# A change to a kernel

A Trainium2 kernel in Tile. Each change is traced through the code before it is run; then its result is given, and at the end why.

## The inputs

The reference program's inputs, by name, type and shape:

~~~text
x: float32 [32, 128, 512]
ctx_2048: float32 [32, 128, 512]
mask_Bx1xSxS2_ff0: float32 [32, 1, 128, 128]
L0_xattn_Wq: float32 [512, 512]
L0_xattn_bq: float32 [512]
L0_xattn_Wk: float32 [512, 128]
L0_xattn_bk: float32 [128]
L0_xattn_Wv: float32 [512, 128]
L0_xattn_bv: float32 [128]
L0_xattn_Wo: float32 [512, 512]
L0_xattn_bo: float32 [512]
L0_xattn_gamma: float32 [512]
L0_xattn_beta: float32 [512]
L1_xattn_ln1_w: float32 [512]
L1_xattn_ln1_b: float32 [512]
L1_xattn_ln2_w: float32 [512]
L1_xattn_ln2_b: float32 [512]
L1_xattn_maa_x: float32 [512]
L1_xattn_maa_w1: float32 [512, 160]
L1_xattn_maa_w2: float32 [5, 32, 512]
L1_xattn_maa_stack: float32 [5, 512]
L1_xattn_time_decay: float32 [512]
L1_xattn_decay_w1: float32 [512, 64]
L1_xattn_decay_w2: float32 [64, 512]
L1_xattn_faaaa: float32 [32, 16]
L1_xattn_Wr: float32 [512, 512]
L1_xattn_Wk: float32 [512, 512]
L1_xattn_Wv: float32 [512, 512]
L1_xattn_Wg: float32 [512, 512]
L1_xattn_Wo: float32 [512, 512]
L1_xattn_gn_w: float32 [512]
L1_xattn_gn_b: float32 [512]
L1_xattn_ffn_maa_k: float32 [512]
L1_xattn_ffn_maa_r: float32 [512]
L1_xattn_ffn_Wk: float32 [512, 512]
L1_xattn_ffn_Wr: float32 [512, 512]
L1_xattn_ffn_Wv: float32 [512, 512]
~~~

## The kernel

This version passes the check below. Parts that the changes do not touch are left out, as marked.

~~~python
from contextlib import ExitStack
from functools import partial
import concourse.bass as bass
import concourse.tile as tile
from concourse import mybir
from concourse._compat import with_exitstack
F32 = mybir.dt.float32
AF = mybir.ActivationFunctionType
ALU = mybir.AluOpType
AX = mybir.AxisListType
P = 128
B = 32
T = 128
E = 512
KC = E // P
G = 2
N = G * T
NG = B // G
S = 16
HC = P // S
DQ = 4
(BQ, LN1W, LN1B, LN2W, LN2B, MAAX, MS0, MS1, MS2, MS3, MS4, TD, U, GNW, GNB, FMK, FMR) = range(17)
NV = 17
@with_exitstack
def xattn_rwkv_kernel(
    ctx: ExitStack,
    tc: tile.TileContext,
    x: bass.AP,
    ctxT: bass.AP,
    prev: bass.AP,
    s0: bass.AP,
    mask: bass.AP,
    Wq: bass.AP,
    Wk: bass.AP,
    Wv: bass.AP,
    Wo0: bass.AP,
    bk: bass.AP,
    bv: bass.AP,
    rows: bass.AP,
    cols: bass.AP,
    maa_w1: bass.AP,
    maa_w2: bass.AP,
    decay_w1: bass.AP,
    decay_w2: bass.AP,
    WrT: bass.AP,
    WkT: bass.AP,
    WvT: bass.AP,
    WgT: bass.AP,
    WoT: bass.AP,
    fWkT: bass.AP,
    fWrT: bass.AP,
    fWvT: bass.AP,
    consts: bass.AP,
    evens: bass.AP,
    out: bass.AP,
):
    nc = tc.nc
    PSUM = bass.MemoryType.PSUM
    cp = ctx.enter_context(tc.tile_pool(name="cp", bufs=1))
    dram = ctx.enter_context(tc.tile_pool(name="dram", bufs=1, space=bass.MemoryType.DRAM))
    ident_t = cp.tile([P, P], F32, name="ident")
    col = cp.tile([P, NV, KC], F32, name="col")
    eps = cp.tile([P, 2], F32, name="eps")
    prevT = cp.tile([P, KC, B, 2], F32, name="prevT")
    nc.sync.dma_start(ident_t, consts[:, 35, :])
# ... lines 66 to 71 stand in the diff
        eng.dma_start(t, w.rearrange("(c p) m -> p c m", p=P))
        return t
    x1d = [dram.tile([T, E], F32, name=f"x1d_{b}") for b in range(B)]
    def layer_norm(pool, src, name, which):
        st = pool.tile([P, nc.vector.BN_STATS_DIM], F32, tag="ln_st", name=f"st_{name}")
        mv = pool.tile([P, nc.vector.BN_AGGR_DIM], F32, tag="ln_mv", name=f"mv_{name}")
        sd = pool.tile([P, 2], F32, tag="ln_sd", name=f"sd_{name}")
        nc.vector.bn_stats(st, src)
        nc.vector.bn_aggr(mv, st)
        nc.scalar.activation(sd[:, 0:1], mv[:, 1:2], AF.Sqrt, bias=eps[:, which : which + 1])
        nc.vector.reciprocal(sd[:, 1:2], sd[:, 0:1])
        z = pool.tile([P, E], F32, tag="z", name=f"z_{name}")
        nc.vector.tensor_scalar(z, src, mv[:, 0:1], sd[:, 1:2], ALU.subtract, ALU.mult)
        return z
    with ExitStack() as sa:
        wa = sa.enter_context(tc.tile_pool(name="wa", bufs=1))
        p1 = sa.enter_context(tc.tile_pool(name="a1", bufs=1))
        p2 = sa.enter_context(tc.tile_pool(name="a2", bufs=2))
        p3 = sa.enter_context(tc.tile_pool(name="a3", bufs=3))
        p4 = sa.enter_context(tc.tile_pool(name="a4", bufs=4))
        ps_sc = sa.enter_context(tc.tile_pool(name="ps_sc", bufs=2, space=PSUM))
        ps_tr = sa.enter_context(tc.tile_pool(name="ps_tr", bufs=2, space=PSUM))
        ps_g = sa.enter_context(tc.tile_pool(name="ps_g", bufs=2, space=PSUM))
        def load_group(gr):
            xs, ms = [], []
            c_sb = p2.tile([P, KC, G, T], F32, tag="ctxT", name=f"ctxT_{gr}")
            for b in range(G):
                x_sb = p4.tile([T, E], F32, tag="x", name=f"x_{gr}_{b}")
                nc.sync.dma_start(x_sb, x[gr * G + b])
                xs.append(x_sb)
                nc.sync.dma_start(
                    c_sb[:, :, b, :], ctxT[gr * G + b].rearrange("(c p) s -> p c s", p=P)
                )
                m_sb = p4.tile([T, T], F32, tag="mask", name=f"mask_{gr}_{b}")
                nc.sync.dma_start(m_sb, mask[gr * G + b])
                ms.append(m_sb)
            return xs, c_sb, ms
        nxt = load_group(0)
        wq = load_w(Wq, E, "wq", wa, nc.scalar)
        wk = load_w(Wk, P, "wk", wa, nc.sync)
        wv = load_w(Wv, P, "wv", wa, nc.sync)
        wo = load_w(Wo0, E, "wo", wa, nc.scalar)
        bk_sb = wa.tile([P, 1], F32, name="bk_sb")
        nc.sync.dma_start(bk_sb, bk)
        ev = wa.tile([P, 2], F32, name="ev")
        nc.sync.dma_start(ev, evens)
        bv_bc = wa.tile([P, P], F32, name="bv_bc")
        nc.sync.dma_start(bv_bc, bv.broadcast_to([P, P]))
        row_bc = wa.tile([P, 3, E], F32, name="row_bc")
        for i in range(3):
            nc.sync.dma_start(row_bc[:, i, :], rows[i : i + 1, :].broadcast_to([P, E]))
        prev_sb = wa.tile([2 * B, E], F32, name="prev_sb")
        nc.sync.dma_start(prev_sb, prev)
        for c in range(KC):
            pt = ps_g.tile([P, E], F32, tag="g", name=f"pprev_{c}")
            nc.tensor.transpose(pt[:, : 2 * B], prev_sb[:, c * P : (c + 1) * P], ident[: 2 * B, : 2 * B])
            nc.vector.tensor_copy(prevT[:, c].rearrange("p b r -> p (b r)"), pt[:, : 2 * B])
        for gr in range(NG):
            xs, c_sb, ms = nxt
            if gr + 1 < NG:
                nxt = load_group(gr + 1)
            xT = p2.tile([P, KC, G, T], F32, tag="xT", name=f"xT_{gr}")
            for b in range(G):
                pt = ps_tr.tile([P, KC, T], F32, tag="tr", name=f"pxT_{gr}_{b}")
                for c in range(KC):
                    nc.tensor.transpose(pt[:, c, :], xs[b][:, c * P : (c + 1) * P], ident)
                nc.scalar.copy(xT[:, :, b, :], pt)
            qT = p2.tile([P, 4, G, T], F32, tag="qT", name=f"qT_{gr}")
            for g in range(4):
                pq = ps_g.tile([P, E], F32, tag="g", name=f"pq_{gr}_{g}")
                for c in range(KC):
                    nc.tensor.matmul(
                        pq[:, :N],
                        wq[:, c, g * P : (g + 1) * P],
                        xT[:, c].rearrange("p b t -> p (b t)"),
                        start=(c == 0),
                        stop=(c == KC - 1),
                    )
                nc.vector.tensor_scalar(
                    qT[:, g].rearrange("p b t -> p (b t)"), pq[:, :N], col[:, BQ, g : g + 1], 0.25, ALU.add, ALU.mult
# ... lines 152 to 154 left out
            for c in range(KC):
                nc.tensor.matmul(
                    pk[:, :N],
# ... lines 158 to 162 left out
            for eo in range(2):
                nc.vector.tensor_scalar(
                    kT[:, :, eo, :],
                    pk[:, :N].rearrange("p (b t) -> p b t", b=G),
                    bk_sb,
                    ev[:, eo : eo + 1],
                    ALU.add,
                    ALU.mult,
                )
            v_sb = p2.tile([T, G, P], F32, tag="v", name=f"v_{gr}")
            for b in range(G):
                pv = ps_g.tile([P, E], F32, tag="g", name=f"pv_{gr}_{b}")
                for c in range(KC):
                    nc.tensor.matmul(
                        pv[:, :P], c_sb[:, c, b, :], wv[:, c, :], start=(c == 0), stop=(c == KC - 1)
                    )
                nc.vector.tensor_add(v_sb[:, b, :], pv[:, :P], bv_bc)
            def weigh(b, o_sb, j, n, pr, rs):
                pT = p2.tile([T, 8, T], F32, tag="pT", name=f"pT_{n}")
                for hh in range(2):
                    pt = ps_tr.tile([P, KC, T], F32, tag="tr", name=f"ppT_{n}_{hh}")
                    for i in range(4):
                        nc.tensor.transpose(pt[:, i, :], pr[:, 4 * hh + i, :], ident)
                    nc.vector.tensor_copy(pT[:, 4 * hh : 4 * hh + 4, :], pt)
                po = ps_g.tile([P, E], F32, tag="g", name=f"po_{n}")
                for h in range(8):
                    kv = 2 * j + h % 2
                    nc.tensor.matmul(
                        po[:, h * S : (h + 1) * S],
                        pT[:, h, :],
                        v_sb[:, b, kv * S : (kv + 1) * S],
                        start=True,
                        stop=True,
                    )
                nc.vector.tensor_tensor(
                    o_sb[:, :, j],
                    po[:, :P].rearrange("p (g e d) -> p g e d", g=4, e=2),
                    rs.rearrange("p (g e) -> p g e", g=4).unsqueeze(3).broadcast_to([T, 4, 2, S]),
                    ALU.mult,
                )
            for b in range(G):
                o_sb = p2.tile([T, 4, 4, 2, S], F32, tag="o", name=f"o_{gr}_{b}")
                units = []
                for j in range(4):
                    n = f"{gr}_{b}_{j}"
                    sc = ps_sc.tile([T, 4, 2, T], F32, tag="sc", name=f"psc_{n}")
                    for g in range(4):
                        nc.tensor.matmul(
                            sc[:, g].rearrange("p e s -> p (e s)"),
                            qT[32 * j : 32 * j + 32, g, b, :],
                            kT[32 * j : 32 * j + 32, b].rearrange("p e s -> p (e s)"),
                            start=True,
                            stop=True,
                        )
                    pr = p3.tile([T, 8, T], F32, tag="pr", name=f"pr_{n}")
                    nc.vector.tensor_tensor(
                        pr,
                        sc.rearrange("p g e s -> p (g e) s"),
                        ms[b].unsqueeze(1).broadcast_to([T, 8, T]),
                        ALU.add,
                    )
                    mx = p3.tile([T, 8], F32, tag="mx", name=f"mx_{n}")
                    nc.vector.tensor_reduce(mx, pr, AX.X, ALU.max)
                    nmx = p3.tile([T, 8], F32, tag="nmx", name=f"nmx_{n}")
                    nc.vector.tensor_scalar_mul(nmx, mx, -1.0)
                    sm = p3.tile([T, 8], F32, tag="sm", name=f"sm_{n}")
                    for h in range(8):
                        nc.scalar.activation(
                            pr[:, h, :], pr[:, h, :], AF.Exp, bias=nmx[:, h : h + 1], accum_out=sm[:, h : h + 1]
                        )
                    rs = p3.tile([T, 8], F32, tag="rs", name=f"rs_{n}")
                    nc.vector.reciprocal(rs, sm)
                    units.append((j, n, pr, rs))
                    if j > 0:
                        weigh(b, o_sb, *units[j - 1])
                weigh(b, o_sb, *units[3])
                n = f"{gr}_{b}"
                oT = p2.tile([P, KC, T], F32, tag="oT", name=f"oT_{n}")
                pt = ps_tr.tile([P, KC, T], F32, tag="tr", name=f"poT_{n}")
                for g in range(4):
                    nc.tensor.transpose(pt[:, g, :], o_sb[:, g].rearrange("p j e d -> p (j e d)"), ident)
                nc.scalar.copy(oT, pt)
                pw = ps_g.tile([P, E], F32, tag="g", name=f"pw_{n}")
                for g in range(4):
                    nc.tensor.matmul(pw, oT[:, g, :], wo[:, g, :], start=(g == 0), stop=(g == 3))
                xb = p2.tile([T, E], F32, tag="xb", name=f"xb_{n}")
                nc.gpsimd.tensor_add(xb, xs[b], row_bc[:, 0, :])
                nc.vector.tensor_add(xb, pw, xb)
                z = layer_norm(p2, xb, f"a_{n}", 0)
                nc.gpsimd.tensor_mul(z, z, row_bc[:, 1, :])
                nc.gpsimd.tensor_add(z, z, row_bc[:, 2, :])
                nc.sync.dma_start(x1d[gr * G + b], z)
            if gr == 0:
# ... lines 256 to 266 stand in the diff
                for d in range(S):
                    nc.scalar.dma_start(
                        wo1[d * HC : (d + 1) * HC], WoT.rearrange("(c h d) m -> d h c m", h=HC, d=S)[d]
                    )
                wv1 = cp.tile([P, KC, E], F32, name="wv1")
                wg1 = cp.tile([P, KC, E], F32, name="wg1")
                for src, dst, n in ((WvT, wv1, "v"), (WgT, wg1, "g")):
                    for half in range(2):
                        tmp = p2.tile([P, 2, E], F32, tag="wtmp", name=f"wtmp_{n}{half}")
                        nc.scalar.dma_start(
                            tmp, src.rearrange("(c p) m -> p c m", p=P)[:, 2 * half : 2 * half + 2, :]
                        )
                        for c in range(2):
                            nc.gpsimd.tensor_copy(
                                dst[:, 2 * half + c].rearrange("p (c d h) -> p c d h", d=S, h=HC),
                                tmp[:, c].rearrange("p (c h d) -> p c d h", h=HC, d=S),
                            )
# ... lines 284 to 289 stand in the diff
                for d in range(S):
                    at = slice(d * HC, (d + 1) * HC)
                    by_d = consts.rearrange("(h d) n m -> d h n m", d=S)[d]
                    nc.scalar.dma_start(take[at], by_d[:, d // 4 * 4 : d // 4 * 4 + 4, :])
                    nc.scalar.dma_start(rows3[at], by_d[:, 32:35, :])
                    nc.scalar.dma_start(
                        gcol[at], cols.rearrange("(h d) v c -> d h v c", d=S)[d][:, GNW : GNB + 1, :]
                    )
                same_t = p1.tile([P, P], F32, name="same")
                nc.scalar.dma_start(same_t, consts[:, 33, :])
                heads8 = same_t.rearrange("p (h d) -> p h d", d=S)[:, :, 0]
                give = cp.tile([P, DQ, DQ, HC], F32, name="give")
                nc.vector.memset(give, 0.0)
                for dd in range(DQ):
                    nc.vector.tensor_copy(give[:, dd, dd, :], heads8)
                share = cp.tile([P, S, HC], F32, name="share")
                nc.vector.tensor_copy(share, heads8.unsqueeze(1).broadcast_to([P, S, HC]))
                centre = cp.tile([P, S, HC], F32, name="centre")
                nc.vector.tensor_copy(centre, rows3[:, 0].rearrange("p (h d) -> p d h", d=S))
                mean = cp.tile([P, 32], F32, name="mean")
                nc.vector.memset(mean, 0.0)
                nc.vector.tensor_copy(mean[:, 0:HC], rows3[:, 2].rearrange("p (h d) -> p h d", d=S)[:, :, 0])
                back_n = p1.tile([P, P], F32, name="back_n")
                nc.vector.memset(back_n, 0.0)
                for c in range(KC):
                    nc.scalar.dma_start(
                        back_n[32 * c : 32 * c + HC], consts.rearrange("(h d) n m -> d h n m", d=S)[0][:, 33, :]
                    )
                back = cp.tile([P, S, HC], F32, name="back")
                nc.vector.tensor_copy(back, back_n.rearrange("p (h d) -> p d h", d=S))
    q1 = ctx.enter_context(tc.tile_pool(name="b1", bufs=1))
# ... lines 321 to 331 stand in the diff
        vx.append(q1.tile([P, KC, G, T + 1], F32, name=f"vx{i}"))
        w4s.append(q1.tile([P, DQ, G, T], F32, name=f"w4{i}"))
# ... lines 334 to 354 stand in the diff
            pt = ps.tile([P, E], F32, tag="g", name=f"pxn{which}_{gr}_{c}")
            for b in range(G):
                nc.tensor.transpose(pt[:, b * T : (b + 1) * T], zs[b][:, c * P : (c + 1) * P], ident)
            nc.scalar.activation(
                xn[:, c, :, 1:],
                pt[:, :N].rearrange("p (b t) -> p b t", b=G),
                AF.Identity,
                bias=col[:, bcol, c : c + 1],
                scale=col[:, wcol, c : c + 1],
            )
        sx = q2.tile([P, KC, G, T], F32, tag="sx", name=f"sx{which}_{gr}")
        nc.vector.tensor_sub(
            sx.rearrange("p c b t -> p (c b) t"),
            xn[:, :, :, 0:T].rearrange("p c b t -> p (c b) t"),
# ... lines 369 to 399 stand in the diff
            for kc in range(KC):
# ... lines 401 to 443 stand in the diff
            for c2 in range(0, KC, 2):
                pps = {}
                for i in ids:
                    pps[i] = ps.tile([P, E], F32, tag="g", name=f"px5_{gr}_{i}_{c2}")
# ... lines 448 to 500 stand in the diff
            ruk = q2.tile([P, G, T], F32, tag="ruk", name=f"ruk_{n}")
            nc.vector.scalar_tensor_tensor(ruk, r, col[:, U, c : c + 1], k[:, :, 1:], ALU.mult, ALU.mult)
# ... lines 503 to 578 stand in the diff
    c = np.zeros((P, 36, P), np.float32)
    for d in range(S):
        c[:, d, :] = head * (at[:, None] == d)
        c[:, 16 + d, :] = head * ((at[None, :] == d) - 1.0 / S)
    c[:, 32, :] = np.eye(P) - head / S
    c[:, 33, :] = head
    c[:, 34, :] = head / S
    c[:, 35, :] = np.eye(P)
    even = (np.arange(P) // S) % 2 == 0
    return c, np.stack([even, ~even], 1).astype(np.float32)
def kernel(**inputs):
    import numpy as np
    import concourse.bacc as bacc
    from concourse.bass_utils import run_bass_kernel_spmd
    i = {k: np.asarray(v) for k, v in inputs.items()}
    ctx_ = i["ctx_2048"]
    a0 = {k[len("L0_xattn_") :]: v for k, v in i.items() if k.startswith("L0_xattn_")}
    a1 = {k[len("L1_xattn_") :]: v for k, v in i.items() if k.startswith("L1_xattn_")}
    def by_g(w):
        return w.reshape(w.shape[:-1] + (8, 4, S)).swapaxes(-3, -2).reshape(w.shape)
    vectors = [by_g(a0["bq"]), a1["ln1_w"], a1["ln1_b"], a1["ln2_w"], a1["ln2_b"], a1["maa_x"]]
    vectors += list(a1["maa_stack"])
    vectors += [a1["time_decay"], a1["faaaa"].reshape(E), a1["gn_w"], a1["gn_b"], a1["ffn_maa_k"], a1["ffn_maa_r"]]
    consts, evens = _constants(np)
    arrays = {
        "x": i["x"],
        "ctxT": ctx_.transpose(0, 2, 1),
        "prev": ctx_[:, 0:2].reshape(2 * B, E),
        "s0": ctx_[:, 2 : 2 + S],
        "mask": i["mask_Bx1xSxS2_ff0"].reshape(B, T, T),
        "Wq": by_g(a0["Wq"]),
        "Wk": a0["Wk"],
        "Wv": a0["Wv"],
        "Wo0": by_g(a0["Wo"].T).T,
        "bk": a0["bk"].reshape(P, 1),
        "bv": a0["bv"].reshape(1, P),
        "rows": np.stack([a0["bo"], a0["gamma"], a0["beta"]]),
        "cols": np.stack(vectors).reshape(NV, KC, P).transpose(2, 0, 1),
        "maa_w1": a1["maa_w1"],
        "maa_w2": a1["maa_w2"].reshape(160, E),
        "decay_w1": a1["decay_w1"],
        "decay_w2": a1["decay_w2"],
        "WrT": a1["Wr"].T,
        "WkT": a1["Wk"].T,
        "WvT": a1["Wv"].T,
        "WgT": a1["Wg"].T,
        "WoT": a1["Wo"].T,
        "fWkT": a1["ffn_Wk"].T,
        "fWrT": a1["ffn_Wr"].T,
        "fWvT": a1["ffn_Wv"].T,
        "consts": consts,
        "evens": evens,
    }
    nc = bacc.Bacc("TRN2", target_bir_lowering=False, num_devices=1)
    sent, args = {}, []
    for name, a in arrays.items():
        a = np.ascontiguousarray(a)
        sent[f"in_{name}_dram"] = a
        args.append(
            nc.dram_tensor(f"in_{name}_dram", a.shape, mybir.dt.from_np(a.dtype), kind="ExternalInput").ap()
        )
    args.append(nc.dram_tensor("out_0_dram", (B, T, E), F32, kind="ExternalOutput").ap())
    with tile.TileContext(nc) as tc:
        xattn_rwkv_kernel(tc, *args)
    r = run_bass_kernel_spmd(nc, [sent], core_ids=[0])
    return r.results[0]["out_0_dram"]
~~~

## The check

Each version is built for the chip and then run in the instruction-level simulator with its race detector on. The run must end, and the outputs must be finite and agree with the reference within bounds. A version can fail by a data race, a semaphore race, a deadlock, NaN or inf, wrong values, a read of memory that it has not written, or a refusal by the build. The simulator fills memory that was never written with NaN and refuses most reads of bytes that still belong to an earlier tile. Tile gives a tile its slot at its first write; tiles of one tag take their slots in the order in which the code first writes them, while other ready work may be reordered; a deadlock over slots is found when the kernel is built.

## Change 1, to the kernel above

~~~diff
--- before.py
+++ after.py
@@ -66,6 +66,8 @@
     nc.sync.dma_start(col, cols)
     nc.vector.memset(eps[:, 0:1], 1e-6)
     nc.vector.memset(eps[:, 1:2], 1e-5)
+    less = cp.tile([P, 1], F32, name="less")
+    nc.gpsimd.memset(less, -0.5)
     ident = ident_t
     def load_w(w, width, name, pool, eng):
         t = pool.tile([P, KC, width], F32, name=name)
@@ -256,11 +258,10 @@
                 w1 = load_w(maa_w1, 160, "w1", cp, nc.scalar)
                 w2 = cp.tile([P, E], F32, name="w2")
                 nc.scalar.dma_start(w2, maa_w2[0:P, :])
-                w2b = cp.tile([32, E], F32, name="w2b")
-                nc.scalar.dma_start(w2b, maa_w2[P:160, :])
                 wd1 = load_w(decay_w1, 64, "wd1", cp, nc.scalar)
-                wd2 = cp.tile([64, E], F32, name="wd2")
-                nc.scalar.dma_start(wd2, decay_w2)
+                wd2 = cp.tile([96, E], F32, name="wd2")
+                nc.scalar.dma_start(wd2[0:64], decay_w2)
+                nc.scalar.dma_start(wd2[64:96], maa_w2[P:160, :])
                 wk1 = load_w(WkT, E, "wk1", cp, nc.scalar)
                 wr1 = load_w(WrT, E, "wr1", cp, nc.scalar)
                 wo1 = cp.tile([P, KC, E], F32, name="wo1")
@@ -284,6 +285,9 @@
                 fk = load_w(fWkT, E, "fk", cp, nc.scalar)
                 fr = load_w(fWrT, E, "fr", cp, nc.scalar)
                 fv = load_w(fWvT, E, "fv", cp, nc.scalar)
+                for w in (wo1, fv):
+                    for c in range(KC):
+                        nc.gpsimd.tensor_scalar_mul(w[:, c], w[:, c], 0.5)
                 take = cp.tile([P, DQ, P], F32, name="take")
                 rows3 = p1.tile([P, 3, P], F32, name="rows3")
                 gcol = cp.tile([P, 2, KC], F32, name="gcol")
@@ -321,11 +325,16 @@
     q2 = ctx.enter_context(tc.tile_pool(name="b2", bufs=2))
     q3 = ctx.enter_context(tc.tile_pool(name="b3", bufs=3))
     q4 = ctx.enter_context(tc.tile_pool(name="b4", bufs=4))
-    ps_vb = ctx.enter_context(tc.tile_pool(name="ps_vb", bufs=2, space=PSUM))
+    q6 = ctx.enter_context(tc.tile_pool(name="b6", bufs=6))
+    ps_vb = ctx.enter_context(tc.tile_pool(name="ps_vb", bufs=3, space=PSUM))
     ps_acc = ctx.enter_context(tc.tile_pool(name="ps_acc", bufs=1, space=PSUM))
-    ps = ctx.enter_context(tc.tile_pool(name="ps", bufs=3, space=PSUM))
+    ps = ctx.enter_context(tc.tile_pool(name="ps", bufs=4, space=PSUM))
     def mat(t):
         return t.rearrange("p d h -> p (d h)")
+    def flat(t):
+        return t.rearrange("p b t -> p (b t)")
+    def whole(t):
+        return t.rearrange("p c b t -> p (c b t)")
     kx, vx, w4s = [], [], []
     for i in range(2):
         kx.append(q1.tile([P, KC, G, T + 1], F32, name=f"kx{i}"))
@@ -334,21 +343,35 @@
         nc.gpsimd.memset(kx[i], 0.0)
         nc.gpsimd.memset(vx[i], 0.0)
         nc.gpsimd.memset(w4s[i], 0.0)
+    class Group:
+        pass
     def load1(gr):
-        x1 = []
+        g = Group()
+        g.gr = gr
+        g.x1 = []
         for b in range(G):
-            t = q4.tile([T, E], F32, tag="x1", name=f"x1_{gr}_{b}")
+            t = q6.tile([T, E], F32, tag="x1", name=f"x1_{gr}_{b}")
             nc.sync.dma_start(t, x1d[gr * G + b])
-            x1.append(t)
-        st = q2.tile([P, G, KC, S], F32, tag="s0", name=f"s0_{gr}")
+            g.x1.append(t)
+        g.st = q3.tile([P, G, KC, S], F32, tag="s0", name=f"s0_{gr}")
         for b in range(G):
             nc.sync.dma_start(
-                st[:, b],
+                g.st[:, b],
                 s0[gr * G + b].rearrange("r e -> (r e)").rearrange("(c p d) -> p c d", c=KC, d=S),
             )
-        return x1, st
-    def shifted(x1, gr, which, wcol, bcol, row):
-        zs = [layer_norm(q2, x1[b], f"{which}_{gr}_{b}", 1) for b in range(G)]
+        return g
+    def norm(src, name):
+        st = q2.tile([P, nc.vector.BN_STATS_DIM], F32, tag="ln_st", name=f"st_{name}")
+        mv = q2.tile([P, nc.vector.BN_AGGR_DIM], F32, tag="ln_mv", name=f"mv_{name}")
+        sd = q2.tile([P, 2], F32, tag="ln_sd", name=f"sd_{name}")
+        nc.vector.bn_stats(st, src)
+        nc.vector.bn_aggr(mv, st)
+        nc.vector.tensor_scalar_add(sd[:, 0:1], mv[:, 1:2], 1e-5)
+        nc.gpsimd.tensor_tensor(sd[:, 1:2], sd[:, 0:1], less[:, 0:1], ALU.pow)
+        z = q4.tile([P, E], F32, tag="z", name=f"z_{name}")
+        nc.vector.tensor_scalar(z, src, mv[:, 0:1], sd[:, 1:2], ALU.subtract, ALU.mult)
+        return z
+    def shift(zs, gr, which, wcol, bcol, row):
         xn = q2.tile([P, KC, G, T + 1], F32, tag="xn", name=f"xn{which}_{gr}")
         nc.scalar.copy(xn[:, :, :, 0], prevT[:, :, gr * G : (gr + 1) * G, row])
         for c in range(KC):
@@ -369,31 +392,20 @@
             xn[:, :, :, 1 : T + 1].rearrange("p c b t -> p (c b) t"),
         )
         return xn, sx
-    def mixed(xn, sx, vec, name):
-        t = q3.tile([P, KC, G, T], F32, tag="x5", name=name)
+    def mixed(xn, sx, vec, pool, tag, name):
+        t = pool.tile([P, KC, G, T], F32, tag=tag, name=name)
         for c in range(KC):
             nc.vector.scalar_tensor_tensor(
                 t[:, c], sx[:, c], col[:, vec, c : c + 1], xn[:, c, :, 1:], ALU.mult, ALU.add
             )
         return t
-    def project(w, src, m0, m, name):
+    def project(w, src, m0, m, name, to=0):
         pp = ps.tile([P, E], F32, tag="g", name=name)
         for c in range(KC):
             nc.tensor.matmul(
-                pp[:m, :N],
-                w[:, c, m0 : m0 + m],
-                src[:, c].rearrange("p b t -> p (b t)"),
-                start=(c == 0),
-                stop=(c == KC - 1),
+                pp[to : to + m, :N], w[:, c, m0 : m0 + m], flat(src[:, c]), start=(c == 0), stop=(c == KC - 1)
             )
-        return pp[:m, :N]
-    def by_token(src, b, w, name):
-        pp = ps.tile([P, E], F32, tag="g", name=name)
-        for c in range(KC):
-            nc.tensor.matmul(pp, src[:, c, b, :], w[:, c, :], start=(c == 0), stop=(c == KC - 1))
-        return pp
-    def flat(t):
-        return t.rearrange("p b t -> p (b t)")
+        return pp[to : to + m, :N]
     def project2(w, src, c, name):
         pp = ps.tile([P, E], F32, tag="g", name=name)
         for i in range(2):
@@ -401,43 +413,29 @@
                 nc.tensor.matmul(
                     pp[:, i * N : (i + 1) * N],
                     w[:, kc, (c + i) * P : (c + i + 1) * P],
-                    src[:, kc].rearrange("p b t -> p (b t)"),
+                    flat(src[:, kc]),
                     start=(kc == 0),
                     stop=(kc == KC - 1),
                 )
         return pp
-    def ds_of(q):
-        return [(2 * (q % 2) + j, 2 * (q // 2) + i) for j in range(2) for i in range(2)]
-    def read_out(q, a, acc):
-        for k in (0, 2, 1, 3):
-            j, dd = ds_of(q)[k]
-            nc.tensor.matmul(
-                acc[32 * j : 32 * j + 32, :N],
-                give[:, dd].rearrange("p e h -> p (e h)"),
-                flat(a[:, k]),
-                start=(dd == 0),
-                stop=(dd == DQ - 1),
-            )
-    def put_out(n, c, acc, own, att, sq):
-        raw = q2.tile([P, G, T], F32, tag="raw", name=f"raw_{n}")
-        nc.vector.tensor_add(flat(raw), acc[:, :N], flat(own))
-        pc = ps.tile([P, E], F32, tag="g", name=f"pc_{n}")
-        nc.tensor.matmul(pc[:, :N], mat(centre), flat(raw), start=True, stop=True)
-        nc.scalar.activation(flat(att[:, c]), pc[:, :N], AF.Copy, scale=gcol[:, 0, c : c + 1])
-        nc.scalar.activation(flat(sq[:, c]), pc[:, :N], AF.Square)
-    late = []
-    nxt = load1(0)
-    for gr in range(NG):
-        x1, st = nxt
-        if gr + 1 < NG:
-            nxt = load1(gr + 1)
-        xn, sx = shifted(x1, gr, "t", LN1W, LN1B, 1)
-        xx = mixed(xn, sx, MAAX, f"xx_{gr}")
-        h0 = q2.tile([P, N], F32, tag="h0", name=f"h0_{gr}")
-        nc.scalar.activation(h0, project(w1, xx, 0, P, f"ph0_{gr}"), AF.Tanh)
-        h1 = q2.tile([32, N], F32, tag="h1", name=f"h1_{gr}")
-        nc.scalar.activation(h1, project(w1, xx, P, 32, f"ph1_{gr}"), AF.Tanh)
-        def x5s(ids):
+    def by_token(src, b, w, name):
+        pp = ps.tile([P, E], F32, tag="g", name=name)
+        for c in range(KC):
+            nc.tensor.matmul(pp, src[:, c, b, :], w[:, c, :], start=(c == 0), stop=(c == KC - 1))
+        return pp
+    def front(g):
+        gr = g.gr
+        def norms():
+            g.zs = [norm(g.x1[b], f"t_{gr}_{b}") for b in range(G)]
+        def turn():
+            g.xn, g.sx = shift(g.zs, gr, "t", LN1W, LN1B, 1)
+            g.xx = mixed(g.xn, g.sx, MAAX, q3, "x5", f"xx_{gr}")
+        def hidden():
+            g.h0 = q1.tile([P, N], F32, tag="h0", name=f"h0_{gr}")
+            nc.scalar.activation(g.h0, project(w1, g.xx, 0, P, f"ph0_{gr}"), AF.Tanh)
+            g.hd = q1.tile([96, N], F32, tag="hd", name=f"hd_{gr}")
+            nc.scalar.activation(g.hd[64:96], project(w1, g.xx, P, 32, f"ph1_{gr}", 64), AF.Tanh)
+        def x5s(*ids):
             ts = {}
             for i in ids:
                 ts[i] = q3.tile([P, KC, G, T], F32, tag="x5", name=f"x5_{gr}_{i}")
@@ -448,53 +446,154 @@
                 for c in (c2, c2 + 1):
                     at = slice((c - c2) * N, (c - c2 + 1) * N)
                     for i in ids:
-                        lo = 32 * (i % 4)
-                        hi, wi = (h0, w2) if i < 4 else (h1, w2b)
+                        lo, hi, wi = (32 * i, g.h0, w2) if i < 4 else (64, g.hd, wd2)
                         nc.tensor.matmul(
-                            pps[i][:, at], wi[lo : lo + 32, c * P : (c + 1) * P], hi[lo : lo + 32, :], start=True, stop=True
+                            pps[i][:, at],
+                            wi[lo : lo + 32, c * P : (c + 1) * P],
+                            hi[lo : lo + 32, :],
+                            start=True,
+                            stop=True,
                         )
                 for i in ids:
                     for c in (c2, c2 + 1):
                         at = slice((c - c2) * N, (c - c2 + 1) * N)
                         nc.vector.scalar_tensor_tensor(
-                            flat(ts[i][:, c]), pps[i][:, at], col[:, MS0 + i, c : c + 1], flat(sx[:, c]), ALU.add, ALU.mult
+                            flat(ts[i][:, c]),
+                            pps[i][:, at],
+                            col[:, MS0 + i, c : c + 1],
+                            flat(g.sx[:, c]),
+                            ALU.add,
+                            ALU.mult,
                         )
             for i in ids:
                 tf = ts[i].rearrange("p c b t -> p (c b) t")
-                nc.gpsimd.tensor_add(tf, tf, xn[:, :, :, 1:].rearrange("p c b t -> p (c b) t"))
+                nc.gpsimd.tensor_add(tf, tf, g.xn[:, :, :, 1:].rearrange("p c b t -> p (c b) t"))
             return [ts[i] for i in ids]
-        xw, xk5 = x5s((1, 0))
-        dd1 = q2.tile([64, N], F32, tag="dd", name=f"dd_{gr}")
-        nc.scalar.activation(dd1, project(wd1, xw, 0, 64, f"pdd_{gr}"), AF.Tanh)
-        ew = q2.tile([P, KC, G, T], F32, tag="ew", name=f"ew_{gr}")
-        for c in range(KC):
-            pp = ps.tile([P, E], F32, tag="g", name=f"pew_{gr}_{c}")
-            nc.tensor.matmul(pp[:, :N], wd2[:, c * P : (c + 1) * P], dd1, start=True, stop=True)
-            nc.scalar.activation(flat(ew[:, c]), pp[:, :N], AF.Exp, bias=col[:, TD, c : c + 1])
-        k5, v5 = kx[gr % 2], vx[gr % 2]
-        r5 = q2.tile([P, KC, G, T], F32, tag="r", name=f"r_{gr}")
+        def mix10():
+            g.xw, g.xk = x5s(1, 0)
+        def decay1():
+            nc.scalar.activation(g.hd[0:64], project(wd1, g.xw, 0, 64, f"pdd_{gr}"), AF.Tanh)
+        def decay2():
+            g.ew = q1.tile([P, KC, G, T], F32, tag="ew", name=f"ew_{gr}")
+            for c in range(KC):
+                pp = ps.tile([P, E], F32, tag="g", name=f"pew_{gr}_{c}")
+                nc.tensor.matmul(pp[:, :N], wd2[0:64, c * P : (c + 1) * P], g.hd[0:64], start=True, stop=True)
+                nc.scalar.activation(flat(g.ew[:, c]), pp[:, :N], AF.Exp, bias=col[:, TD, c : c + 1])
         def heads(src, w, dst, tag):
             for c in range(0, KC, 2):
                 pp = project2(w, src, c, f"p{tag}_{gr}_{c}")
                 nc.scalar.copy(dst[:, c : c + 2], pp.rearrange("p (c b t) -> p c b t", c=2, b=G))
-        heads(xk5, wk1, k5[:, :, :, 1:], "k")
-        xv5, xr5 = x5s((2, 3))
-        heads(xv5, wv1, v5[:, :, :, 1:], "v")
-        heads(xr5, wr1, r5, "r")
-        gt = q2.tile([P, KC, G, T], F32, tag="gt", name=f"gt_{gr}")
-        (xg5,) = x5s((4,))
-        for c in range(0, KC, 2):
-            pp = project2(wg1, xg5, c, f"pg_{gr}_{c}")
-            nc.scalar.activation(gt[:, c : c + 2].rearrange("p c b t -> p (c b t)"), pp, AF.Silu)
-        att = q1.tile([P, KC, G, T], F32, tag="att", name=f"att_{gr}")
-        sq = q1.tile([P, KC, G, T], F32, tag="sq", name=f"sq_{gr}")
+        def keys():
+            g.k = kx[gr % 2]
+            heads(g.xk, wk1, g.k[:, :, :, 1:], "k")
+        def mix23():
+            g.xv, g.xr = x5s(2, 3)
+        def values():
+            g.v = vx[gr % 2]
+            heads(g.xv, wv1, g.v[:, :, :, 1:], "v")
+        def receptances():
+            g.r = q2.tile([P, KC, G, T], F32, tag="r", name=f"r_{gr}")
+            heads(g.xr, wr1, g.r, "r")
+        def mix4():
+            (g.xg,) = x5s(4)
+        def gates():
+            g.gt = q2.tile([P, KC, G, T], F32, tag="gt", name=f"gt_{gr}")
+            for c in range(0, KC, 2):
+                pp = project2(wg1, g.xg, c, f"pg_{gr}_{c}")
+                gc = whole(g.gt[:, c : c + 2])
+                nc.scalar.activation(gc, pp, AF.Tanh, scale=0.5)
+                nc.vector.scalar_tensor_tensor(gc, gc, 1.0, pp, ALU.add, ALU.mult)
+        return [norms, turn, hidden, mix10, decay1, keys, mix23, values, receptances, mix4, gates, decay2]
+    def tail(g):
+        gr = g.gr
+        def spreads():
+            nc.gpsimd.tensor_tensor(g.rstd, g.rstd, less.broadcast_to([P, N]), ALU.pow)
+        def gate():
+            for c2 in range(0, KC, 2):
+                pbs = [ps.tile([P, E], F32, tag="g", name=f"pb_{gr}_{c2 + i}") for i in range(2)]
+                for i in range(2):
+                    at = slice(32 * (c2 + i), 32 * (c2 + i) + 32)
+                    nc.tensor.matmul(pbs[i][:, :N], mat(back)[at], g.rstd[at], start=True, stop=True)
+                for i in range(2):
+                    c = c2 + i
+                    nc.vector.tensor_mul(flat(g.att[:, c]), pbs[i][:, :N], flat(g.att[:, c]))
+                    nc.vector.scalar_tensor_tensor(
+                        flat(g.gt[:, c]), flat(g.att[:, c]), gcol[:, 1, c : c + 1], flat(g.gt[:, c]), ALU.add, ALU.mult
+                    )
+        def wo(b):
+            nc.vector.tensor_add(g.x1[b], by_token(g.gt, b, wo1, f"pwo_{gr}_{b}"), g.x1[b])
+        def norms():
+            g.z2 = [norm(g.x1[b], f"c_{gr}_{b}") for b in range(G)]
+        def turn():
+            xn2, sx2 = shift(g.z2, gr, "c", LN2W, LN2B, 0)
+            g.yk = mixed(xn2, sx2, FMK, q2, "x6", f"xk_{gr}")
+            g.yr = mixed(xn2, sx2, FMR, q2, "x6", f"xr_{gr}")
+        def kk():
+            g.kk = q3.tile([P, KC, G, T], F32, tag="x5", name=f"kk_{gr}")
+            for c in range(0, KC, 2):
+                pp = project2(fk, g.yk, c, f"pkk_{gr}_{c}")
+                kc = whole(g.kk[:, c : c + 2])
+                nc.scalar.activation(kc, pp, AF.Relu)
+                nc.scalar.activation(kc, kc, AF.Square)
+        g.rr = [None] * G
+        def rr(b):
+            g.rr[b] = q4.tile([T, E], F32, tag="z", name=f"rr_{gr}_{b}")
+            nc.scalar.activation(g.rr[b], by_token(g.yr, b, fr, f"prr_{gr}_{b}"), AF.Tanh, scale=0.5)
+        def kv(b):
+            t = g.rr[b]
+            nc.vector.scalar_tensor_tensor(t, t, 1.0, by_token(g.kk, b, fv, f"pkv_{gr}_{b}"), ALU.add, ALU.mult)
+            nc.gpsimd.tensor_add(t, t, g.x1[b])
+            nc.sync.dma_start(out[gr * G + b], t)
+        return [
+            spreads,
+            gate,
+            partial(wo, 0),
+            partial(wo, 1),
+            norms,
+            turn,
+            kk,
+            partial(rr, 0),
+            partial(rr, 1),
+            partial(kv, 0),
+            partial(kv, 1),
+        ]
+    def ds_of(q):
+        return [(2 * (q % 2) + j, 2 * (q // 2) + i) for j in range(2) for i in range(2)]
+    late = []
+    def read_out(q, a, acc):
+        for i in (0, 2, 1, 3):
+            j, dd = ds_of(q)[i]
+            nc.tensor.matmul(
+                acc[32 * j : 32 * j + 32, :N],
+                give[:, dd].rearrange("p e h -> p (e h)"),
+                flat(a[:, i]),
+                start=(dd == 0),
+                stop=(dd == DQ - 1),
+            )
+    def put_out(g, c, acc, own):
+        n = f"{g.gr}_{c}"
+        raw = q1.tile([P, G, T], F32, tag="raw", name=f"raw_{n}")
+        nc.vector.tensor_add(flat(raw), acc[:, :N], flat(own))
+        pc = ps.tile([P, E], F32, tag="g", name=f"pc_{n}")
+        nc.tensor.matmul(pc[:, :N], mat(centre), flat(raw), start=True, stop=True)
+        nc.scalar.activation(flat(g.att[:, c]), pc[:, :N], AF.Copy, scale=gcol[:, 0, c : c + 1])
+        sq = q2.tile([P, N], F32, tag="sq", name=f"sq_{n}")
+        nc.scalar.activation(sq, pc[:, :N], AF.Square)
+        at = slice(32 * c, 32 * c + 32)
+        pvar = ps.tile([P, E], F32, tag="g", name=f"pvar_{n}")
+        nc.tensor.matmul(pvar[at, :N], mean, sq, start=True, stop=True)
+        nc.scalar.activation(g.rstd[at], pvar[at, :N], AF.Identity, bias=eps[at, 1:2])
+    def recurrence(g, between):
+        gr = g.gr
+        g.att = q1.tile([P, KC, G, T], F32, tag="att", name=f"att_{gr}")
+        g.rstd = q2.tile([P, N], F32, tag="rstd", name=f"rstd_{gr}")
         for c in range(KC):
             n = f"{gr}_{c}"
-            k, v, r = k5[:, c], v5[:, c], r5[:, c]
+            k, v, r = g.k[:, c], g.v[:, c], g.r[:, c]
             w4 = w4s[c % 2]
             nc.scalar.activation(
                 w4[:, :, :, 1:T],
-                ew[:, c, :, 0 : T - 1].unsqueeze(1).broadcast_to([P, DQ, G, T - 1]),
+                g.ew[:, c, :, 0 : T - 1].unsqueeze(1).broadcast_to([P, DQ, G, T - 1]),
                 AF.Exp,
                 scale=-1.0,
             )
@@ -503,76 +602,66 @@
             pd = ps.tile([P, E], F32, tag="g", name=f"pd_{n}")
             nc.tensor.matmul(pd[:, :N], mat(share), flat(ruk), start=True, stop=True)
             own = q2.tile([P, G, T], F32, tag="own", name=f"own_{n}")
-            nc.vector.tensor_tensor(
-                own, pd[:, :N].rearrange("p (b t) -> p b t", b=G), v[:, :, 1:], ALU.mult
-            )
-            acc = ps_acc.tile([P, E], F32, tag="acc", name=f"acc_{n}")
+            nc.vector.tensor_tensor(own, pd[:, :N].rearrange("p (b t) -> p b t", b=G), v[:, :, 1:], ALU.mult)
+            acc = None
             for q in range(4):
-                vb = ps_vb.tile([P, DQ, G, T], F32, tag="vb", name=f"vb_{n}_{q}")
-                for i in (0, 2, 1, 3):
-                    j, dd = ds_of(q)[i]
-                    at = slice(32 * j, 32 * j + 32)
-                    nc.tensor.matmul(vb[:, i], take[at, dd, :], v[at, :, 0:T], start=True, stop=True)
-                while late:
-                    late.pop(0)()
-                j0, d0 = ds_of(q)[0]
+                ds = ds_of(q)
+                vbs = [ps_vb.tile([P, 2, G, T], F32, tag="vb", name=f"vb_{n}_{q}_{j}") for j in range(2)]
+                for i in range(2):
+                    for j in range(2):
+                        row, dd = ds[2 * j + i]
+                        at = slice(32 * row, 32 * row + 32)
+                        nc.tensor.matmul(vbs[j][:, i], take[at, dd, :], v[at, :, 0:T], start=True, stop=True)
+                a = q3.tile([P, DQ, G, T], F32, tag="a", name=f"a_{n}_{q}")
+                j0, d0 = ds[0]
                 nc.scalar.copy(
-                    vb[:, :, :, 0].rearrange("p (j i) b -> p j i b", j=2),
-                    st[:, :, c].rearrange("p b (j i) -> p j i b", j=4)[:, j0 : j0 + 2, d0 : d0 + 2],
+                    a[:, :, :, 0].rearrange("p (j i) b -> p j i b", j=2),
+                    g.st[:, :, c].rearrange("p b (j i) -> p j i b", j=4)[:, j0 : j0 + 2, d0 : d0 + 2],
                 )
-                nc.vector.tensor_tensor(
-                    vb[:, :, :, 1:T],
-                    vb[:, :, :, 1:T],
-                    k[:, :, 1:T].unsqueeze(1).broadcast_to([P, DQ, G, T - 1]),
-                    ALU.mult,
-                )
-                a = q3.tile([P, DQ, G, T], F32, tag="a", name=f"a_{n}_{q}")
+                for j in range(2):
+                    nc.vector.tensor_tensor(
+                        a[:, 2 * j : 2 * j + 2, :, 1:T],
+                        vbs[j][:, :, :, 1:T],
+                        k[:, :, 1:T].unsqueeze(1).broadcast_to([P, 2, G, T - 1]),
+                        ALU.mult,
+                    )
+                af = a.rearrange("p d b t -> p (d b t)")
                 nc.vector.tensor_tensor_scan(
-                    a.rearrange("p d b t -> p (d b t)"),
-                    w4.rearrange("p d b t -> p (d b t)"),
-                    vb.rearrange("p d b t -> p (d b t)"),
-                    0.0,
-                    ALU.mult,
-                    ALU.add,
+                    af, w4.rearrange("p d b t -> p (d b t)"), af, 0.0, ALU.mult, ALU.add
                 )
                 ad = a.rearrange("p d b t -> p d (b t)")
                 nc.gpsimd.tensor_mul(ad, ad, flat(r).unsqueeze(1).broadcast_to([P, DQ, N]))
-                late.append(partial(read_out, q, a, acc))
-            late.append(partial(put_out, n, c, acc, own, att, sq))
-        while late:
-            late.pop(0)()
-        pvar = ps.tile([P, E], F32, tag="g", name=f"pvar_{gr}")
-        for c in range(KC):
-            nc.tensor.matmul(pvar[32 * c : 32 * c + 32, :N], mean, flat(sq[:, c]), start=True, stop=True)
-        rstd = q2.tile([P, N], F32, tag="rstd", name=f"rstd_{gr}")
-        nc.scalar.activation(rstd, pvar[:, :N], AF.Sqrt, bias=eps[:, 1:2])
-        nc.vector.reciprocal(rstd, rstd)
-        for c2 in range(0, KC, 2):
-            pbs = [ps.tile([P, E], F32, tag="g", name=f"pb_{gr}_{c2 + i}") for i in range(2)]
-            for i in range(2):
-                at = slice(32 * (c2 + i), 32 * (c2 + i) + 32)
-                nc.tensor.matmul(pbs[i][:, :N], mat(back)[at], rstd[at], start=True, stop=True)
-            for i in range(2):
-                c = c2 + i
-                nc.vector.tensor_mul(flat(att[:, c]), pbs[i][:, :N], flat(att[:, c]))
-                nc.vector.scalar_tensor_tensor(
-                    flat(gt[:, c]), flat(att[:, c]), gcol[:, 1, c : c + 1], flat(gt[:, c]), ALU.add, ALU.mult
-                )
-        for b in range(G):
-            nc.vector.tensor_add(x1[b], by_token(gt, b, wo1, f"pwo_{gr}_{b}"), x1[b])
-        xn2, sx2 = shifted(x1, gr, "c", LN2W, LN2B, 0)
-        xk = mixed(xn2, sx2, FMK, f"xk_{gr}")
-        xr = mixed(xn2, sx2, FMR, f"xr_{gr}")
-        kk = q3.tile([P, KC, G, T], F32, tag="x5", name=f"kk_{gr}")
-        for c in range(KC):
-            nc.scalar.activation(flat(kk[:, c]), project(fk, xk, c * P, P, f"pkk_{gr}_{c}"), AF.Relu)
-            nc.scalar.activation(flat(kk[:, c]), flat(kk[:, c]), AF.Square)
-        for b in range(G):
-            rr = q2.tile([T, E], F32, tag="rr", name=f"rr_{gr}_{b}")
-            nc.scalar.activation(rr, by_token(xr, b, fr, f"prr_{gr}_{b}"), AF.Sigmoid)
-            nc.vector.tensor_mul(rr, by_token(kk, b, fv, f"pkv_{gr}_{b}"), rr)
-            nc.gpsimd.tensor_add(rr, rr, x1[b])
-            nc.sync.dma_start(out[gr * G + b], rr)
+                between(4 * c + q)
+                if len(late) > 1:
+                    late.pop(0)()
+                if acc is None:
+                    acc = ps_acc.tile([P, E], F32, tag="acc", name=f"acc_{n}")
+                def out_of(q=q, a=a, acc=acc, c=c, own=own):
+                    read_out(q, a, acc)
+                    if q == 3:
+                        put_out(g, c, acc, own)
+                late.append(out_of)
+    def merged(xs, ys):
+        both = [((i + 0.5) / len(xs), 0, f) for i, f in enumerate(xs)]
+        both += [((i + 0.5) / len(ys), 1, f) for i, f in enumerate(ys)]
+        return [f for _, _, f in sorted(both, key=lambda e: e[:2])]
+    groups = {0: load1(0), 1: load1(1)}
+    for f in front(groups[0]):
+        f()
+    for gr in range(NG):
+        before = tail(groups.pop(gr - 1)) if gr else []
+        behind = front(groups[gr + 1]) if gr + 1 < NG else []
+        pieces = merged(before, behind)
+        def between(i):
+            for f in pieces[i * len(pieces) // 16 : (i + 1) * len(pieces) // 16]:
+                f()
+        recurrence(groups[gr], between)
+        if gr + 2 < NG:
+            groups[gr + 2] = load1(gr + 2)
+    while late:
+        late.pop(0)()
+    for f in tail(groups[NG - 1]):
+        f()
 def _constants(np):
     head = np.kron(np.eye(P // S), np.ones((S, S)))
     at = np.arange(P) % S
~~~

### Trace

1. The diff in order.
 - `less` [P,1] in `cp`, filled with -0.5 on GpSimd.
 - `w2b` goes; its rows move to `wd2[64:96]`, `wd2` growing to 96 partitions.
 - `wo1` and `fv` are halved in place on GpSimd.
 - Pools: new `q6`, `ps_vb` 2→3, `ps` 3→4, `ps_acc` 1.
 - `load1` returns a `Group`; `norm` replaces Sqrt and reciprocal by `ALU.pow`; `z` has four slots.
 - `mixed` takes pool and tag; `project` gains `to`.
 - `front` (12 closures) and `tail` (11) replace the straight body.
 - `vb` is split into two one-bank tiles, and the scan runs in place on `a`.
 - `put_out` now writes `g.rstd` one quadrant per `c`.
 - `recurrence`, `merged` and the driver interleave the closures with the deferred `late` list.

2. PSUM banks. `vb` is [P,2,2,128] fp32, 2048 bytes, one bank, three slots; `acc` one; `g` [P,512], four. The sum is 8 of 8 banks, so it fits.

3. SBUF bytes per partition.
 - `cp`: eight weights 65536; `w1` 2560, `w2` 2048, `wd1` 1024, `wd2` 2048, `take` 2048, `prevT` 1024, `ident` 512, `give`/`share`/`centre`/`back` 2048, small ones 512 with padding: 79360.
 - b pools: `kx`/`vx` 16512, `w4s` 8192, `x1` 12288, `s0` 1536, `z` 8192, norm scraps 192, `xn` 8256, `sx` 8192, `x5` 12288, `x6` 8192, `h0`+`hd` 2048, `ew` 4096, `r` 8192, `gt` 8192, `att` 4096, `rstd` 2048, `ruk` 2048, `own` 2048, `raw` 1024, `sq` 2048, `a` 12288: 131968.
 - Total 211328. The Trainium skill's SBUF page gives about 208 KiB usable. It fits with about 1,500 to spare on the printed tags.

4. Operand partitions. `project(w1, g.xx, P, 32, ..., 64)` writes `pp[64:96]`, and Tanh puts it in `g.hd[64:96]`. For i = 4 the matmul takes `wd2[64:96]` and `hd[64:96]`, both starting at partition 64. `decay2` uses rows 0:64 of both, written by `decay1`. These match.

5. Does the halving agree with the gates? `gates` forms (tanh(x/2)+1)·x, twice Silu, and `wo1` carries 0.5. `kv` forms (tanh(x/2)+1)·kv, twice the sigmoid product, and `fv` carries 0.5. Both are consistent.

6. Can slots of `x5` deadlock? Within one merged pass the writes come as `xx`, x5_1, x5_0, x5_2, x5_3, `kk`, x5_4. `kk` (position 6.5/11 = 0.59) takes x5_0's slot, last read by `keys` (5.5/12 = 0.46). x5_4 (0.79) takes x5_2's, read by `values` (0.625). The next tile to take `kk`'s slot comes after `kv`. Each release lies earlier in the code, so no cycle.

7. The single-slot tiles. `ew` of the next group is written in `between(15)`, after the last `w4` read of this one at the head of c = 3. `acc` is first written by the first `read_out` of a new c, after the old `put_out`. `a` has three slots for the current tile plus two pending. No cycle shows here.

8. Now the `late` list. The order inside q is `between(4 * c + q)`, then `if len(late) > 1: late.pop(0)()`, then `late.append(out_of)`. In group 0, c = 0: after q0 one entry, after q1 two, at q2 one pops and one is added. From then it holds two. At the end of group 0 it holds (c3,q2) and (c3,q3), and only the latter runs `put_out(g, 3, ...)`. Nothing drains the list between groups; `while late` stands after the whole loop.

9. Question: who writes all of `g.rstd` before `spreads` reads it? The writers are `nc.scalar.activation(g.rstd[at], pvar[at, :N], ...)` with `at = slice(32 * c, 32 * c + 32)`, so rows 96:128 come only from `put_out` for c = 3. The reader is `nc.gpsimd.tensor_tensor(g.rstd, g.rstd, less.broadcast_to([P, N]), ALU.pow)` over 128 rows.

10. Place `spreads` at gr = 1. `before` has 11 entries, `behind` 12, `pieces` 23. Sort keys: front `norms` 0.5/12 = 0.0417, `spreads` 0.5/11 = 0.0455, front `turn` 0.125, `gate` 0.136. So pieces[0] is front `norms` and pieces[1] is `spreads`. `between(0)` runs [0:23//16] = [0:1]; `between(1)` runs [1:46//16] = [1:2], which is `spreads`.

11. Walk gr = 1, c = 0. At q0: `between(0)` runs front `norms`, the pop runs (c3,q2) of group 0, and one is appended; `late` = [(c3,q3) of group 0, (c0,q0) of group 1]. At q1: `between(1)` runs `spreads` of group 0. Only afterwards does the pop run (c3,q3) and so `put_out` for c = 3. The read of `rstd[96:128]` precedes its only write.

12. Could scheduling rescue it? Dependencies follow the order traced: `spreads` reads and writes the tile first, and the later `rstd[96:128]` write must come after. Reordering cannot put that write in front. Rows 0:96 are written: c = 2's (q3) entry was popped in c = 3's q1. Rows 96:128 of this slot have no writer under this tile. The bytes are either never written or belonged to a tile of the closed first-phase pools. Afterwards the ACT write would leave var+eps unpowered in those rows, so even a tolerant read would give wrong scaling for chunk 3 through `pbs`.

13. The last group: `while late` drains before `tail(groups[NG - 1])`, so that one is sound. Group 0's tail at gr = 1 is met first.

14. Weighing: banks, space, slots and scaling close. The early `spreads` read of `rstd[96:128]` is certain on every schedule. A read of unwritten or stale bytes is expected first, at gr = 1; NaN or wrong values would only follow from it.

Verdict before the run: it reads memory that it has not written, or goes out of bounds (chance of passing: 3 in 100).

### Result

The version read memory that it had not written, or went out of bounds.

~~~text
RuntimeError: Attempt to read data for sbuf tensor rstd_0_8349 (id: 1216) accessed memory that's potentially conflicting with
  - pT_15_1_2_7997 (line 183, id: 1174)
~~~

## Trying a fix

Step 11 found this fault. `rstd_0_8349` (id 1216) is group 0's tile, read by its `spreads` before `put_out` for c = 3 fills rows 96:128. The message's second tensor, `pT_15_1_2_7997` (line 183, id 1174), is a first-phase tile whose bytes lie there.

~~~diff
--- before.py
+++ after.py
@@ -632,7 +632,7 @@
                 ad = a.rearrange("p d b t -> p d (b t)")
                 nc.gpsimd.tensor_mul(ad, ad, flat(r).unsqueeze(1).broadcast_to([P, DQ, N]))
-                between(4 * c + q)
                 if len(late) > 1:
                     late.pop(0)()
+                between(4 * c + q)
                 if acc is None:
                     acc = ps_acc.tile([P, E], F32, tag="acc", name=f"acc_{n}")
~~~

With the pop first, q0 of the next group runs (c3,q2) and q1 runs (c3,q3), including `put_out`, before `between(1)` runs `spreads`. The last pass, with 11 pieces, also places `spreads` at `between(1)`. `gate` comes at `between(2)`, ahead of the new `att` write at step 5. `a` still needs three slots and `acc` one. The remaining risk is a later fault that this early stop hid, such as a race or a value error. Chance of passing: 87 in 100.

The patched version passed the check.

The pass confirms the trace-order repair in this check; the patched version was not run on a chip. It cures the fault: the c = 3 write of `g.rstd` is now traced before `spreads` in both the 23-piece and the 11-piece passes. The interleaving stays whole. Each `between` slice now follows at most one older deferred entry, and its `ps` tiles come behind that entry's. The printed code shows no other early reader.

## Why change 1 failed

For most reads, the `ALU.pow` of `spreads` among them, a tile must be written over all the rows that the read takes before that read is traced. Tile then orders the read after the writes; it cannot put a later-traced write in front. The check's text gives the first sentence, in that it fails a read of memory not written, and the message shows a case of it.

Before the change, `while late` drained the list within each group, ahead of `pvar`, and one activation wrote all of `rstd` just before its reader.

A chip would be harmed too (not run): in the failing order `put_out` later overwrites rows 96:128 with variance plus eps, never raised to -0.5, and `gate`, in `between(2)`, multiplies by it.

The trace in hindsight. Steps 8 to 11 decided it. Step 4 is false where it says "rows 0:64 of both, written by `decay1`": `decay1` writes only `hd[0:64]`, while `wd2[0:64]` comes from a DMA. Step 11's "precedes its only write" is false: `spreads` itself also writes those rows. Step 12's "have no writer under this tile" is false for the same reason, and `put_out` for c = 3 also writes them, after the read. The message settles step 12's either-or: the bytes had been an earlier tile's. The sum of 211328 recounts for the printed tags, and the patched version keeps these sizes and passes.

To carry over. When work is deferred in a list that pops late and other closures are interleaved by index, replay the first trips after a group boundary and check that each deferred writer runs before the first reader of the rows that it writes.
